# A change to a kernel

A Trainium2 kernel in raw Bass. Each change is traced through the code before it is run; then its result is given, and at the end why.

## The inputs

From the reference program:

~~~python
kernel_name = 'mk_gnn_resnorm_d1_gnn_r8_5285e3'
~~~

The reference program's inputs, by name, type and shape:

~~~text
x: float32 [6250, 128]
src: int32 [200000]
dst: int32 [200000]
L0_gnn_W1: float32 [128, 128]
L0_gnn_b1: float32 [128]
L0_gnn_g1: float32 [128]
L0_gnn_bt1: float32 [128]
L0_gnn_We1: float32 [256, 128]
L0_gnn_be1: float32 [128]
L0_gnn_We2: float32 [128, 1]
L0_gnn_be2: float32 [1]
L0_gnn_Wn1: float32 [128, 128]
L0_gnn_bn1: float32 [128]
L0_gnn_Wn2: float32 [128, 1]
L0_gnn_bn2: float32 [1]
L0_gnn_Wg: float32 [256, 128]
L0_gnn_bg: float32 [128]
L0_gnn_g2: float32 [128]
L0_gnn_bt2: float32 [128]
~~~

## The kernel

This version passes the check below. Parts that the changes do not touch are left out, as marked.

~~~python
import concourse.bass as bass
from concourse import mybir
from contextlib import ExitStack
def gnn_layer(nc, x, src, dst, W1, b1, g1, bt1, We1, be1, We2, be2, Wg, bg, g2, bt2, out):
    f32, bf16, i32, u32 = mybir.dt.float32, mybir.dt.bfloat16, mybir.dt.int32, mybir.dt.uint32
    ALU, ACT, AX = mybir.AluOpType, mybir.ActivationFunctionType, mybir.AxisListType.X
    ds = bass.ds
    P = 128
    EPS = 1e-5
    N, D = x.shape
    E = src.shape[0]
    BLOCKS = -(-N // P)
    LAST = N - (BLOCKS - 1) * P
    STEP = 7
    STEPS = BLOCKS // STEP
    assert D == P and STEPS * STEP == BLOCKS and 96 < LAST < P
    BIG = P * BLOCKS - 1
    W = STEP * D
# ... lines 19 to 25 stand in the diff
    RW = 2048
    RT, RG = RW // P, RW // GE
    ROWS = GROUPS * GE // RW
    FULL = E // RW
    REST = E - FULL * RW
    assert ROWS * RW == GROUPS * GE and 96 < ROWS <= P and FULL == ROWS - 1 and REST
    STAGED = HALF * TILES
# ... lines 33 to 38 stand in the diff
    with ctx:
        def sb(name, shape, dt=f32):
            return ctx.enter_context(nc.sbuf_tensor(name, shape, dt))
        def sem(name):
            return ctx.enter_context(nc.semaphore(name))
        table = nc.dram_tensor("node_table", [BLOCKS * P, 2 * D], f32)
        b_table = nc.dram_tensor("b_table", [NODES, 3 * D], bf16)
        first_dram = nc.dram_tensor("first_dram", [1, GROUPS], f32)
        x_all = sb("x_all", [P, BLOCKS, D])
        h_all = sb("h_all", [P, BLOCKS, D])
        hT_all = sb("hT_all", [P, BLOCKS * P])
        aggrT = sb("aggrT", [P, NODES])
        a_all = aggrT[:, 0:BLOCKS * D].rearrange("p (b f) -> p b f", f=D)
        src_idx = sb("src_idx", [P, EDGE_TILES + SLOTS * TILES], i32)
        dst_in = sb("dst_in", [P, EDGE_TILES])
        region = sb("region", [P, SLOTS * TILES * 2 * D])
        src_rows = region[0:ROWS, 0:RW].bitcast(i32)
        dst_rows = region[0:ROWS, RW:2 * RW].bitcast(i32)
# ... lines 57 to 62 stand in the diff
        onehotT = sb("onehotT", [P, 2, TILES, P], bf16)
        weighted = sb("weighted", [P, 2, TILES, P])
        score = sb("score", [P, 2, TILES])
# ... lines 66 to 79 stand in the diff
        shifts = sb("shifts", [P, BLOCKS + 1])
        eps = sb("eps", [P, 1])
# ... lines 82 to 89 stand in the diff
        first_int = sb("first_int", [P, RG], i32)
        span_int = sb("span_int", [P, RG], i32)
        first_row = sb("first_row", [1, LAG + GROUPS + B_AHEAD], i32)
        more_row = sb("more_row", [1, GROUPS], i32)
        most_more = sb("most_more", [1, 1], i32)
# ... lines 95 to 105 stand in the diff
        iota = psum[:, 6 * BANK:6 * BANK + P]
        x_in = [sem(f"x_in{i}") for i in range(STEPS)]
        x_ready = sem("x_ready")
        src_loaded = sem("src_loaded")
        dst_loaded = sem("dst_loaded")
        params_in = sem("params_in")
        pads_set = sem("pads_set")
# ... lines 113 to 115 left out
        src_cast = sem("src_cast")
        dst_cast = sem("dst_cast")
        cols_T = sem("cols_T")
        cols_out = sem("cols_out")
        extremes_set = sem("extremes_set")
        first_set = sem("first_set")
        span_set = sem("span_set")
# ... lines 123 to 126 left out
        local_set = sem("local_set")
        xT_psum = sem("xT_psum")
        xT_set = sem("xT_set")
        pre_psum = sem("pre_psum")
        pre_set = sem("pre_set")
        stats_set = sem("stats_set")
# ... lines 133 to 158 stand in the diff
        gathered = [sem(f"gathered{i}") for i in range(SLOTS)]
        b_loaded = [sem(f"b_loaded{i}") for i in range(WINDOWS)]
        groups_ready = sem("groups_ready")
# ... lines 162 to 170 left out
        weighted_set = sem("weighted_set")
        sum_psum = sem("sum_psum")
        aggr_set = sem("aggr_set")
# ... lines 174 to 195 stand in the diff
            return t.rearrange("p (b f) -> p b f", f=D)
        def ring_a(slot):
            return ring[:, slot * TILES:(slot + 1) * TILES, 0:D]
        def counts(eng, r):
            held = {k: eng.snap(r * SLOTS + (k + LEAD), min_val=1, max_val=GROUPS + LEAD) for k in range(-4, SLOTS)}
# ... lines 201 to 230 left out
        def add_sums(eng, i, first):
            return eng.tensor_tensor(aggrT[:, ds(first, P)], aggrT[:, ds(first, P)], ps_sum[i], ALU.add)
        block = ctx.enter_context(nc.Block())
        @block.sync
        def _(sp):
            x_blocks = x[0:(BLOCKS - 1) * P, :].rearrange("(b p) f -> p b f", p=P)
            for i in range(STEPS):
# ... lines 238 to 244 stand in the diff
                sp.sem_inc(x_ready, 1)
            sp.wait_ge(first_set, 2)
            sp.dma_start(first_row[0:1, LAG:LAG + GROUPS], first_int[0:ROWS, :]).then_inc(rows_in, 16)
            sp.dma_start(first_dram[0:1, :].rearrange("o (p g) -> (o p) g", g=RG), least[0:ROWS, :]).then_inc(bc_moved, 16)
            sp.wait_ge(span_set, 1)
            sp.dma_start(more_row[0:1, :], span_int[0:ROWS, :]).then_inc(rows_in, 16)
# ... lines 251 to 265 stand in the diff
            for i in range(STEPS):
                sp.wait_ge(lo_set, i + 1)
                sp.dma_start(b_tab[:, i * STEP:(i + 1) * STEP], b_parts[:, i % 2]).then_inc(b_stored[i % 2], 16)
            def load_window(group, window):
                first = sp.value_load(first_row[0:1, ds(group + LAG, 1)], min_val=0, max_val=BIG)
                sp.dma_start(b_window[:, window, :, :], b_table[ds(first, P), :].rearrange("p (k f) -> p k f", k=3)).then_inc(b_loaded[window], 16)
# ... lines 272 to 278 left out
            with sp.Fori(0, ROUNDS) as r:
                at = counts(sp, r)
                for k in range(SLOTS):
                    sp.wait_ge(gathered[k], (r + 1) * (16 * TILES))
                    sp.sem_inc(groups_ready, 1)
                    if k % HALF == HALF - 1:
# ... lines 285 to 291 stand in the diff
            for half in range(2):
                sp.wait_ge(idx_staged[half], 16 * (ROUNDS + 1))
            for j in range(WINDOWS):
                sp.wait_ge(b_loaded[j], 16 * (GROUPS // WINDOWS + (j < B_AHEAD)))
            sp.wait_ge(more_set, 1)
            any_more = sp.value_load(most_more[0:1, 0:1], min_val=0, max_val=BLOCKS)
            with sp.If(any_more > 0):
                sp.wait_ge(edges_done, 1)
                done = sp.alloc_register("sp_done")
                sp.reg_mov(done, 1)
                sp.sem_inc(more["aggr"], 1)
                with sp.Fori(0, GROUPS) as g:
                    n = sp.snap(done, min_val=1, max_val=GROUPS * BLOCKS)
                    sp.wait_ge(more["aggr"], n)
                    sp.dma_start(idx_stage[:, 0, 0:TILES], src_idx[:, ds(g * TILES, TILES)]).then_inc(more["staged"], 16)
                    first = sp.value_load(first_row[0:1, ds(g + LAG, 1)], min_val=0, max_val=BIG)
# ... lines 308 to 315 left out
            with sp.Fori(0, STEPS - 1) as i:
                sp.wait_ge(out_set, i + 1)
                sp.dma_start(steps(out_blocks, i), steps(h_all, i)).then_inc(stored, 16)
            sp.wait_ge(out_set, STEPS)
            sp.dma_start(out_blocks[:, (STEPS - 1) * STEP:BLOCKS - 1, :], h_all[:, (STEPS - 1) * STEP:BLOCKS - 1, :]).then_inc(stored, 16)
            sp.dma_start(out[(BLOCKS - 1) * P:N, :], h_all[0:LAST, BLOCKS - 1, :]).then_inc(stored, 16)
            sp.wait_ge(stored, 16 * (STEPS + 1))
        @block.gpsimd
        def _(pool):
            pool.memset(src_idx[:, EDGE_TILES:], 0).then_inc(consts_set, 1)
            pool.memset(ident[:, :], 0.0).then_inc(consts_zeroed, 1)
            pool.memset(eps[:, :], EPS).then_inc(consts_set, 1)
            pool.iota(iota_sb[:, :], pattern=[[1, P]], base=0, channel_multiplier=0,
                      allow_small_or_imprecise_dtypes=True).then_inc(consts_set, 1)
            pool.iota(shifts[:, :], pattern=[[P, BLOCKS + 1]], base=0, channel_multiplier=0,
                      allow_small_or_imprecise_dtypes=True).then_inc(consts_set, 1)
            pool.wait_ge(consts_zeroed, 1)
            pool.affine_select(out=ident[:, :], in_=ident[:, :], compare_op=ALU.not_equal, fill=1.0,
                               base=0, pattern=[[-1, P]], channel_multiplier=1).then_inc(consts_set, 1)
# ... lines 335 to 344 stand in the diff
                    if k % HALF == 0:
                        pool.wait_ge(idx_staged[half], (r + 1) * 16)
                    pool.wait_ge(slots_free, r * SLOTS + (k + 1))
                    pool.sem_inc(pool_turn, 1)
                    for t in range(TILES):
                        pool.indirect_dma_start(
                            out=ring[:, k * TILES + t, :], out_offset=None, in_=table[:, :],
# ... lines 352 to 355 left out
            with pool.If(any_more > 0):
                with pool.Fori(0, GROUPS) as g:
                    pool.wait_ge(more["staged"], (g + 1) * 16)
                    pool.sem_inc(pool_turn, 1)
                    for t in range(TILES):
                        pool.indirect_dma_start(
# ... lines 362 to 367 stand in the diff
            act.dma_start(b1_bc[:, :], b1.rearrange("(o f) -> o f", o=1).to_broadcast([P, D])).then_inc(first_params_in, 16)
            act.wait_ge(pads_set, 2)
# ... lines 370 to 377 stand in the diff
            act.dma_start(wg_sb[:, :, :], Wg.rearrange("(c k) f -> k c f", c=2)).then_inc(params_in, 16)
# ... lines 379 to 421 stand in the diff
            act.sem_inc(weighted_set, LEAD - 2)
            def weigh_group(at, k):
                act.wait_ge(score_set, at(k))
                sigmoid_score(act, k % 2).then_inc(weight_set, 1)
                act.wait_ge(weight_set, at(k))
                act.wait_ge(sum_psum, at(k - 2))
                weigh(act, k % 2, k % 4).then_inc(weighted_set, 1)
            with act.Fori(0, ROUNDS) as r:
                at = counts(act, r)
                for k in range(SLOTS):
                    act.wait_ge(onehotT_psum, at(k))
                    act.wait_ge(z_psum, at(k - 2))
                    act.activation(onehotT[:, k % 2], ps_onehotT[k % 2], ACT.Copy).then_inc(onehotT_set, 1)
# ... lines 435 to 438 left out
            with act.If(any_more > 0):
                done = act.alloc_register("act_done")
                act.reg_mov(done, 1)
                with act.Fori(0, GROUPS) as g:
                    last = act.value_load(last_window[0:1, ds(g, 1)], min_val=2, max_val=BLOCKS)
                    with act.Fori(1, last) as w:
                        n = act.snap(done, min_val=1, max_val=GROUPS * BLOCKS)
                        act.wait_ge(more["onehotT_psum"], n)
                        act.activation(onehotT[:, 0], ps_onehotT[0], ACT.Copy).then_inc(more["onehotT"], 1)
                        act.wait_ge(more["score"], n)
                        sigmoid_score(act, 0).then_inc(more["weight"], 1)
                        act.wait_ge(more["weight"], n)
# ... lines 451 to 519 stand in the diff
            pe.wait_ge(edge_ready, 1)
            def sum_group(at, k):
                pe.wait_ge(weighted_set, at(k))
                pe.wait_ge(aggr_set, at(k - 2))
                sum_rows(pe, k % 2, k % SLOTS).then_inc(sum_psum, 1)
            with pe.Fori(0, ROUNDS) as r:
                at = counts(pe, r)
                loaded = [pe.snap((r * 2 + j + 1) * 16, min_val=16, max_val=32 * ROUNDS) for j in range(2)]
                for k in range(SLOTS):
                    pe.wait_ge(onehot_set, at(k))
                    pe.wait_ge(onehotT_set, at(k - 2))
                    transpose_onehot(pe, k % 4, k % 2).then_inc(onehotT_psum, 1)
                    sum_group(at, k - 2)
                    pe.wait_ge(score_set, at(k - 2))
                    pe.wait_ge(b_loaded[k % WINDOWS], loaded[k // WINDOWS])
                    pe.wait_ge(onehotT_set, at(k))
# ... lines 536 to 540 left out
            with pe.If(any_more > 0):
                done = pe.alloc_register("pe_done")
                pe.reg_mov(done, 1)
                with pe.Fori(0, GROUPS) as g:
                    last = pe.value_load(last_window[0:1, ds(g, 1)], min_val=2, max_val=BLOCKS)
                    with pe.Fori(1, last) as w:
                        n = pe.snap(done, min_val=1, max_val=GROUPS * BLOCKS)
                        pe.wait_ge(more["onehot"], n)
                        transpose_onehot(pe, 0, 0).then_inc(more["onehotT_psum"], 1)
                        pe.wait_ge(more["onehotT"], n)
                        pe.wait_ge(more["b_loaded"], n * 16)
                        spread_b(pe, 0, 0).then_inc(more["z_psum"], 1)
# ... lines 553 to 653 stand in the diff
                dve.wait_ge(z_psum, at(k))
                add_a(dve, k % 2, k % SLOTS).then_inc(z_added, 1)
                dve.wait_ge(z_added, at(k))
                score_edges(dve, k % 2).then_inc(score_set, 1)
            def add_group(at, k, group):
                first = dve.value_load(first_row[0:1, ds(group + LAG, 1)], min_val=0, max_val=BIG)
                dve.wait_ge(sum_psum, at(k))
                dve.wait_ge(aggr_set, at(k - 1))
                add_sums(dve, k % 2, first).then_inc(aggr_set, 1)
            with dve.Fori(0, ROUNDS) as r:
                at = counts(dve, r)
                for k in range(SLOTS):
                    dve.wait_ge(weighted_set, at(k - 4))
                    spread_onehot(dve, dst_in[:, ds(r * (SLOTS * TILES) + k * TILES, TILES)], onehot[:, k % 4]).then_inc(onehot_set, 1)
# ... lines 668 to 676 left out
            with dve.If(any_more > 0):
                done = dve.alloc_register("dve_done")
                dve.reg_mov(done, 1)
                with dve.Fori(0, GROUPS) as g:
                    first = dve.value_load(first_row[0:1, ds(g + LAG, 1)], min_val=0, max_val=BIG)
                    last = dve.value_load(last_window[0:1, ds(g, 1)], min_val=2, max_val=BLOCKS)
                    with dve.Fori(1, last) as w:
                        n = dve.snap(done, min_val=1, max_val=GROUPS * BLOCKS)
                        dve.tensor_scalar(shifted[:, :], dst_in[:, ds(g * TILES, TILES)], shifts[:, ds(w, 1)], None, ALU.subtract).then_inc(more["shifted"], 1)
# ... lines 686 to 688 left out
                        dve.wait_ge(more["gathered"], (g + 1) * (16 * TILES))
# ... lines 690 to 692 left out
                        dve.wait_ge(more["sum_psum"], n)
                        at_node = dve.snap((first + w * P).with_bounds(min_val=0, max_val=BIG + P))
                        add_sums(dve, 0, at_node).then_inc(more["aggr"], 1)
# ... lines 696 to 733 stand in the diff
    import numpy as _np
    import concourse.bacc as _bacc
# ... lines 736 to 747 left out
~~~

## The check

Each version is built for the chip and then run in the instruction-level simulator with its race detector on. The run must end, and the outputs must be finite and agree with the reference within bounds. A version can fail by a data race, a semaphore race, a deadlock, NaN or inf, wrong values, a read of memory that it has not written, or a refusal by the build. The simulator fills memory that was never written with NaN and refuses most reads of bytes that still belong to an earlier tile. The race detector takes semaphore waits and drains, with what follows from them, as order. Queue order serves between TensorE's matmuls and transposes, except in the row-tile case below; on another engine it does not order a compute instruction's write after an earlier compute instruction's read, whatever the distance. It also counts as data races, when nothing orders them, two engines on one PSUM bank and 32-partition quadrant, reads included; two matmuls from different row tiles of one tiling mode into one bank and quadrant; and two Pool instructions in which different Q7 cores both read or both write the same 16 partitions, the cores being counted from each operand's start partition. A wait on an engine's compute instruction covers its earlier compute instructions. Most reads of SBUF or PSUM bytes last written under another tensor's name are refused, padding included.

## Change 1, to the kernel above

~~~diff
--- before.py
+++ after.py
@@ -19,7 +19,7 @@
     TILES = 4
     SLOTS = 8
     HALF = SLOTS // 2
-    AHEAD = 4
+    AHEAD = 6
     GE = TILES * P
     GROUPS = -(-E // (GE * SLOTS)) * SLOTS
     ROUNDS = GROUPS // SLOTS
@@ -33,6 +33,7 @@
     EDGE_TILES = GROUPS * TILES
     WINDOWS = 4
     B_AHEAD = 3
+    SPLIT = 5
     LAG = 2
     NODES = (BLOCKS + 2) * P
     ctx = ExitStack()
@@ -57,6 +58,7 @@
         src_rows_f = region[0:ROWS, 2 * RW:3 * RW]
         dst_rows_f = region[0:ROWS, 3 * RW:4 * RW]
         ring = region[:, :].rearrange("p (t f) -> p t f", f=2 * D)
+        gates = region[:, 0:BLOCKS * P]
         idx_stage = sb("idx_stage", [P, 2, STAGED], i32)
         b_window = sb("b_window", [P, WINDOWS, 3, D], bf16)
         onehot = sb("onehot", [P, 4, TILES, P], bf16)
@@ -66,14 +68,14 @@
         weight = sb("weight", [P, 2, TILES])
         relu_dot = sb("relu_dot", [P, 2, TILES, D], bf16)
         shifted = sb("shifted", [P, TILES])
-        tmp = sb("tmp", [P, W])
+        xT = sb("xT", [P, 2, W])
         b_f = sb("b_f", [P, 2, W])
         b_parts = sb("b_parts", [P, 2, STEP, 3, D], bf16)
-        gate = sb("gate", [P, W])
         stats = sb("stats", [P, 2, STEP, 6])
         mv = sb("mv", [P, BLOCKS, 2])
         sd = sb("sd", [P, BLOCKS])
         rstd = sb("rstd", [P, BLOCKS])
+        shift = sb("shift", [P, BLOCKS])
         ident = sb("ident", [P, P])
         ident_bf = sb("ident_bf", [P, P], bf16)
         iota_sb = sb("iota_sb", [P, P])
@@ -82,8 +84,8 @@
         w1_sb = sb("w1_sb", [P, D])
         we1_sb = sb("we1_sb", [P, 2 * D])
         wg_sb = sb("wg_sb", [P, 2, D])
-        b1_bc, g1_bc, bt1_bc, be1_bc, we2_bc, bg_bc, g2_bc, bt2_bc = (
-            sb(n, [P, D]) for n in ("b1_bc", "g1_bc", "bt1_bc", "be1_bc", "we2_bc", "bg_bc", "g2_bc", "bt2_bc"))
+        b1_bc, be1_bc, we2_bc, g2_bc, bt2_bc = (sb(n, [P, D]) for n in ("b1_bc", "be1_bc", "we2_bc", "g2_bc", "bt2_bc"))
+        g1_col, bt1_col, bg_col = (sb(n, [P, 1]) for n in ("g1_col", "bt1_col", "bg_col"))
         be2_bc = sb("be2_bc", [P, 1])
         least = sb("least", [P, RG])
         greatest = sb("greatest", [P, RG])
@@ -95,11 +97,11 @@
         last_window = sb("last_window", [1, GROUPS], i32)
         first_bc = sb("first_bc", [P, GROUPS])
         psum = ctx.enter_context(nc.psum_tensor("psum", [P, 4096], f32))
-        ps_x = psum[:, 0:W]
-        ps_h = psum[:, 1024:1024 + W]
-        ps_a = psum[:, 2048:2048 + W]
-        ps_b = psum[:, 3072:3072 + W]
         BANK = 512
+        ps_pair = [psum[:, 2 * i * BANK:2 * i * BANK + W] for i in range(4)]
+        ps_x, ps_pre, ps_a, ps_h = ps_pair
+        ps_b = [ps_pair[3], ps_pair[2]]
+        ps_gate, ps_mix = ps_pair[0:2], ps_pair[2:4]
         ps_onehotT = [psum[:, i * BANK:(i + 1) * BANK].bitcast(bf16)[:, 0:GE].rearrange("p (t n) -> p t n", n=P) for i in range(2)]
         ps_z = [psum[:, (2 + i) * BANK:(3 + i) * BANK].rearrange("p (t f) -> p t f", f=D) for i in range(2)]
         ps_sum = [psum[:, (4 + i) * BANK:(4 + i) * BANK + P] for i in range(2)]
@@ -133,26 +135,27 @@
         mv_set = sem("mv_set")
         sd_set = sem("sd_set")
         rstd_set = sem("rstd_set")
-        centred = sem("centred")
+        shift_set = sem("shift_set")
         normed = sem("normed")
+        normedT_psum = sem("normedT_psum")
+        hT_set = sem("hT_set")
+        h_psum = sem("h_psum")
         h_set = sem("h_set")
-        hT_psum = sem("hT_psum")
-        hT_set = sem("hT_set")
         a_psum = sem("a_psum")
+        a_set = sem("a_set")
         b_psum = sem("b_psum")
-        a_set = sem("a_set")
-        b_set = sem("b_set")
         table_stored = sem("table_stored")
         hi_set = sem("hi_set")
         rest1_set = sem("rest1_set")
         mid_set = sem("mid_set")
         lo_set = sem("lo_set")
+        aggr_begun = sem("aggr_begun")
+        wsum_set = sem("wsum_set")
         edge_ready = sem("edge_ready")
         edges_done = sem("edges_done")
         all_done = sem("all_done")
         b_padded = sem("b_padded")
         b_stored = [sem(f"b_stored{i}") for i in range(2)]
-        aggr_psum = sem("aggr_psum")
         first_params_in = sem("first_params_in")
         xb_set = sem("xb_set")
         idx_staged = [sem(f"idx_staged{i}") for i in range(2)]
@@ -174,22 +177,32 @@
         more = {n: sem("more_" + n) for n in ("staged", "gathered", "b_loaded", "shifted", "onehot", "onehotT_psum", "onehotT",
                                               "z_psum", "z_added", "score", "weight", "weighted", "sum_psum", "aggr")}
         gate_psum = sem("gate_psum")
-        gate_in = sem("gate_in")
         gate_set = sem("gate_set")
-        diff_set = sem("diff_set")
         gated = sem("gated")
+        gated_psum = sem("gated_psum")
         mixed = sem("mixed")
         mv2_set = sem("mv2_set")
         sd2_set = sem("sd2_set")
+        shift2_set = sem("shift2_set")
+        normed2 = sem("normed2")
+        scaled2 = sem("scaled2")
         y_set = sem("y_set")
         mv3_set = sem("mv3_set")
         sd3_set = sem("sd3_set")
+        shift3_set = sem("shift3_set")
         out_set = sem("out_set")
         stored = sem("stored")
         LEAD = 5
         PARAMS = 10
         def steps(t, i):
             return t[:, ds(i * STEP, STEP)]
+        def at_step(t, i):
+            return t[:, i * STEP:(i + 1) * STEP]
+        def columns(t, i):
+            return t[:, i * W:(i + 1) * W]
+        def list_columns(n):
+            q = n % 4
+            return psum[:, BANK * q:BANK * q + 4 * ROWS].rearrange("q (j p) -> q j p", j=4)
         def step_bc(v):
             return v[:, :].unsqueeze(1).to_broadcast([P, STEP, D])
         def grid(t):
@@ -238,7 +251,7 @@
                 n = STEP if i < STEPS - 1 else STEP - 1
                 sp.dma_start(x_all[:, i * STEP:i * STEP + n, :],
                              x_blocks[:, i * STEP:i * STEP + n, :]).then_inc(x_in[i], 16)
-            sp.wait_ge(pads_set, 5)
+            sp.wait_ge(pads_set, 4)
             sp.dma_start(x_all[0:LAST, BLOCKS - 1, :], x[(BLOCKS - 1) * P:N, :]).then_inc(x_in[STEPS - 1], 16)
             for i in range(STEPS):
                 sp.wait_ge(x_in[i], 16 if i < STEPS - 1 else 32)
@@ -251,15 +264,19 @@
             sp.wait_ge(bc_moved, 16)
             sp.dma_start(first_bc[:, :], first_dram[0:1, :].to_broadcast([P, GROUPS])).then_inc(bc_in, 16)
             tab = table[:, :].rearrange("(b p) f -> p b f", p=P)
-            with sp.Fori(0, STEPS) as i:
+            def store_table(i):
                 sp.wait_ge(h_set, i + 1)
                 sp.dma_start(steps(tab, i)[:, :, D:2 * D], steps(h_all, i)).then_inc(table_stored, 16)
                 sp.wait_ge(a_set, i + 1)
                 sp.dma_start(steps(tab, i)[:, :, 0:D], steps(a_all, i)).then_inc(table_stored, 16)
-            sp.wait_ge(cols_out, 8)
+            with sp.Fori(0, STEPS - 1) as i:
+                store_table(i)
+            sp.wait_ge(cols_out, 4)
             for half in range(2):
                 sp.dma_start(idx_stage[:, half, :], src_idx[:, half * STAGED:(half + 1) * STAGED]).then_inc(idx_staged[half], 16)
             sp.sem_inc(slots_free, AHEAD)
+            store_table(STEPS - 1)
+            sp.wait_ge(pads_set, 5)
             for i in range(2):
                 sp.dma_start(b_table[(BLOCKS + i) * P:(BLOCKS + i + 1) * P, :].rearrange("p (k f) -> p k f", k=3), onehot[:, i, 0:3, :]).then_inc(b_padded, 16)
             b_tab = b_table[0:BLOCKS * P, :].rearrange("(b p) (k f) -> p b k f", p=P, k=3)
@@ -285,7 +302,7 @@
                         half = k // HALF
                         sp.dma_start(idx_stage[:, half, :],
                                      src_idx[:, ds((r + 1) * (SLOTS * TILES) + half * STAGED, STAGED)]).then_inc(idx_staged[half], 16)
-                    sp.wait_ge(sum_psum, at(k - AHEAD))
+                    sp.wait_ge(sum_psum, at(k + AHEAD - SLOTS))
                     sp.sem_inc(slots_free, 1)
                     sp.wait_ge(z_psum, at(k - 1))
                     load_window(r * SLOTS + (k + B_AHEAD), (k + B_AHEAD) % WINDOWS)
@@ -335,10 +352,11 @@
             pool.wait_ge(src_loaded, 32)
             pool.tensor_copy(src_rows_f, src_rows).then_inc(src_cast, 1)
             pool.wait_ge(params_in, 16 * PARAMS)
-            pool.wait_ge(xT_psum, STEPS)
             with pool.Fori(0, STEPS) as i:
+                pool.wait_ge(xT_psum, i + 1)
                 pool.tensor_tensor(steps(x_all, i), steps(x_all, i), step_bc(bt2_bc), ALU.add).then_inc(xb_set, 1)
             pool.wait_ge(table_stored, 32 * STEPS)
+            pool.wait_ge(cols_T, 8)
             with pool.Fori(0, ROUNDS) as r:
                 for k in range(SLOTS):
                     half, c = k // HALF, (k % HALF) * TILES
@@ -362,6 +380,10 @@
                             out=ring[:, t, :], out_offset=None, in_=table[:, :],
                             in_offset=bass.IndirectOffsetOnAxis(ap=idx_stage[:, 0, t:t + 1].bitcast(u32), axis=0),
                         ).then_inc(more["gathered"], 16)
+            pool.wait_ge(xb_set, STEPS)
+            with pool.Fori(0, STEPS) as i:
+                pool.wait_ge(scaled2, i + 1)
+                pool.tensor_tensor(steps(h_all, i), steps(h_all, i), steps(x_all, i), ALU.add).then_inc(y_set, 1)
         @block.scalar
         def _(act):
             act.dma_start(w1_sb[:, :], W1[:, :]).then_inc(first_params_in, 16)
@@ -370,8 +392,9 @@
             for rows, edges, loaded in ((dst_rows, dst, dst_loaded), (src_rows, src, src_loaded)):
                 act.dma_start(rows[0:FULL, :], edges[0:FULL * RW].rearrange("(p e) -> p e", e=RW)).then_inc(loaded, 16)
                 act.dma_start(rows[FULL:ROWS, 0:REST], edges[FULL * RW:E].rearrange("(p e) -> p e", p=1)).then_inc(loaded, 16)
-            for dst_bc, v in ((g1_bc, g1), (bt1_bc, bt1), (be1_bc, be1), (we2_bc, We2.rearrange("f o -> (f o)")),
-                              (bg_bc, bg), (g2_bc, g2), (bt2_bc, bt2), (be2_bc, be2)):
+            for col, v in ((g1_col, g1), (bt1_col, bt1), (bg_col, bg)):
+                act.dma_start(col[:, :], v.rearrange("(f o) -> f o", o=1)).then_inc(params_in, 16)
+            for dst_bc, v in ((be1_bc, be1), (we2_bc, We2.rearrange("f o -> (f o)")), (g2_bc, g2), (bt2_bc, bt2), (be2_bc, be2)):
                 n = v.shape[0]
                 act.dma_start(dst_bc[:, :], v.rearrange("(o f) -> o f", o=1).to_broadcast([P, n])).then_inc(params_in, 16)
             act.dma_start(we1_sb[:, :].rearrange("k (c f) -> k c f", c=2), We1.rearrange("(c k) f -> k c f", c=2)).then_inc(params_in, 16)
@@ -379,43 +402,50 @@
             act.preload_act_table(ACT.Sqrt)
             act.wait_ge(consts_set, 5)
             act.activation(ident_bf[:, :], ident[:, :], ACT.Copy).then_inc(ident_bf_set, 1)
-            act.wait_ge(dst_loaded, 32)
-            act.activation(dst_rows_f, dst_rows, ACT.Copy).then_inc(dst_cast, 1)
-            for n in range(8):
-                rows, q = n // 4, n % 4
-                act.wait_ge(cols_T, n + 1)
-                ps = psum[:, 512 * n:512 * n + 4 * ROWS].rearrange("q (j p) -> q j p", j=4)
-                col = (dst_in[:, :] if rows == 0 else src_idx[:, 0:EDGE_TILES]).rearrange("q (p j) -> q j p", j=RT)
-                act.activation(col[:, 4 * q:4 * q + 4, :], ps, ACT.Copy).then_inc(cols_out, 1)
-            with act.Fori(0, STEPS) as i:
+            def xT_out(i):
                 act.wait_ge(xT_psum, i + 1)
-                act.activation(tmp[:, :], ps_x, ACT.Copy).then_inc(xT_set, 1)
-            act.wait_ge(mv_set, STEPS)
-            act.activation(sd[:, :], mv[:, :, 1], ACT.Sqrt, bias=eps[:, 0:1]).then_inc(sd_set, 1)
-            def relu_h(i, n):
-                act.wait_ge(normed, n)
-                act.activation(steps(h_all, i), steps(h_all, i), ACT.Relu).then_inc(h_set, 1)
-            def hT_out(i, n):
-                act.wait_ge(hT_psum, n)
-                act.activation(hT_all[:, ds(i * W, W)], ps_x, ACT.Copy).then_inc(hT_set, 1)
-            def a_out(i, n):
-                act.wait_ge(a_psum, n)
-                act.activation(steps(a_all, i), grid(ps_a), ACT.Copy).then_inc(a_set, 1)
-            relu_h(0, 1)
-            hT_out(0, 1)
-            with act.Fori(0, STEPS - 1) as i:
-                relu_h(i + 1, i + 2)
-                a_out(i, i + 1)
-                hT_out(i + 1, i + 2)
-            a_out(STEPS - 1, STEPS)
+                act.activation(xT[:, i % 2, :], ps_x, ACT.Copy).then_inc(xT_set, 1)
+            def deviations(b0, b1):
+                return act.activation(sd[:, b0:b1], mv[:, b0:b1, 1], ACT.Sqrt, bias=eps[:, 0:1])
+            def normalise(i):
+                for b in range(i * STEP, (i + 1) * STEP):
+                    last = act.activation(h_all[:, b, :], h_all[:, b, :], ACT.Identity, bias=shift[:, b:b + 1], scale=rstd[:, b:b + 1])
+                return last
+            xT_out(0)
+            for turn in range(STEPS + 2):
+                i = turn - 2
+                if i >= 0:
+                    act.wait_ge(params_in, 16 * PARAMS)
+                    act.wait_ge(normedT_psum, i + 1)
+                    act.activation(columns(hT_all, i), ps_h, ACT.Relu, bias=bt1_col[:, 0:1], scale=g1_col[:, 0:1]).then_inc(hT_set, 1)
+                if turn + 1 < STEPS:
+                    xT_out(turn + 1)
+                if 1 <= turn <= STEPS:
+                    act.wait_ge(shift_set, turn)
+                    normalise(turn - 1).then_inc(normed, 1)
+                if i >= 0:
+                    act.wait_ge(h_psum, i + 1)
+                    act.activation(at_step(h_all, i), grid(ps_h), ACT.Copy).then_inc(h_set, 1)
+                if turn < STEPS:
+                    act.wait_ge(mv_set, turn + 1)
+                    deviations(turn * STEP, (turn + 1) * STEP).then_inc(sd_set, 1)
+                if turn == 3:
+                    act.wait_ge(dst_loaded, 32)
+                    act.activation(dst_rows_f, dst_rows, ACT.Copy).then_inc(dst_cast, 1)
+            def middle(i):
+                act.wait_ge(rest1_set, i + 1)
+                act.activation(b_parts[:, i % 2, :, 1, :], grid(b_f[:, i % 2, :]), ACT.Copy).then_inc(mid_set, 1)
             for i in range(STEPS):
-                b_step = grid(b_f[:, i % 2, :])
-                act.wait_ge(b_set, i + 1)
+                act.wait_ge(b_psum, i + 1)
                 if i >= 2:
                     act.wait_ge(b_stored[i % 2], 16 * (i // 2))
-                act.activation(b_parts[:, i % 2, :, 0, :], b_step, ACT.Copy).then_inc(hi_set, 1)
-                act.wait_ge(rest1_set, i + 1)
-                act.activation(b_parts[:, i % 2, :, 1, :], b_step, ACT.Copy).then_inc(mid_set, 1)
+                act.activation(b_parts[:, i % 2, :, 0, :], grid(ps_b[i % 2]), ACT.Copy).then_inc(hi_set, 1)
+                if i:
+                    middle(i - 1)
+            middle(STEPS - 1)
+            act.wait_ge(table_stored, 32 * STEPS)
+            with act.Fori(0, STEPS) as i:
+                act.activation(aggrT[:, ds(i * W, W)], hT_all[:, ds(i * W, W)], ACT.Copy, scale=-1.0).then_inc(aggr_begun, 1)
             act.preload_act_table(ACT.Sigmoid)
             act.sem_inc(onehotT_set, LEAD - 1)
             act.sem_inc(weight_set, LEAD - 2)
@@ -451,69 +481,100 @@
                         weigh(act, 0, 0).then_inc(more["weighted"], 1)
                         act.reg_add(done, done, 1)
             for i in range(STEPS):
-                act.wait_ge(gate_in, i + 1)
-                if i:
-                    act.wait_ge(gated, i)
-                act.activation(gate[:, :], ps_a, ACT.Sigmoid).then_inc(gate_set, 1)
-            act.wait_ge(mv2_set, STEPS)
-            act.activation(sd[:, :], mv[:, :, 1], ACT.Sqrt, bias=eps[:, 0:1]).then_inc(sd2_set, 1)
-            act.wait_ge(mv3_set, STEPS)
-            act.activation(sd[:, :], mv[:, :, 1], ACT.Sqrt, bias=eps[:, 0:1]).then_inc(sd3_set, 1)
+                act.wait_ge(gate_psum, i + 1)
+                act.activation(columns(gates, i), ps_gate[i % 2], ACT.Sigmoid, bias=bg_col[:, 0:1]).then_inc(gate_set, 1)
+            act.wait_ge(mv2_set, SPLIT)
+            deviations(0, SPLIT * STEP).then_inc(sd2_set, 1)
+            for turn in range(STEPS + 2):
+                if turn == 1:
+                    act.wait_ge(mv2_set, STEPS)
+                    deviations(SPLIT * STEP, BLOCKS).then_inc(sd2_set, 1)
+                if turn < STEPS:
+                    act.wait_ge(shift2_set, 1 if turn < SPLIT else 2)
+                    normalise(turn).then_inc(normed2, 1)
+                if turn >= 2:
+                    act.wait_ge(shift3_set, turn - 1)
+                    normalise(turn - 2).then_inc(out_set, 1)
+                if 1 <= turn <= STEPS:
+                    act.wait_ge(mv3_set, turn)
+                    deviations((turn - 1) * STEP, turn * STEP).then_inc(sd3_set, 1)
         @block.tensor
         def _(pe):
             pe.wait_ge(consts_set, 5)
             pe.wait_ge(ident_bf_set, 1)
-            for n in range(8):
-                pe.wait_ge(dst_cast if n < 4 else src_cast, 1)
-                rows = dst_rows_f if n < 4 else src_rows_f
+            def transpose_list(n):
+                rows = src_rows_f if n < 4 else dst_rows_f
                 for j in range(4):
                     c = (4 * (n % 4) + j) * P
-                    last = pe.transpose(psum[:, BANK * n + j * ROWS:BANK * n + (j + 1) * ROWS], rows[:, c:c + P], ident[0:ROWS, 0:ROWS])
-                last.then_inc(cols_T, 1)
-            def transpose_x(i, n):
-                pe.wait_ge(x_ready, n)
-                if n != 1:
-                    pe.wait_ge(xT_set, n - 1)
+                    last = pe.transpose(list_columns(n)[:, j, :], rows[:, c:c + P], ident[0:ROWS, 0:ROWS])
+                return last
+            def transpose_x(i):
+                pe.wait_ge(x_ready, i + 1)
+                if i:
+                    pe.wait_ge(xT_set, i)
                 for t in range(STEP):
                     last = pe.transpose(ps_x[:, t * P:(t + 1) * P], x_all[:, i * STEP + t, :], ident[:, :])
                 last.then_inc(xT_psum, 1)
-            def product_x(i, n):
-                pe.wait_ge(xT_set, n)
-                if n != 1:
-                    pe.wait_ge(pre_set, n - 1)
+            def product_x(i):
+                pe.wait_ge(xT_set, i + 1)
+                if i:
+                    pe.wait_ge(pre_set, i)
                 for t in range(STEP):
-                    last = pe.matmul(ps_h[:, t * P:(t + 1) * P], tmp[:, t * P:(t + 1) * P], w1_sb[:, :], start=True, stop=True)
+                    last = pe.matmul(ps_pre[:, t * P:(t + 1) * P], xT[:, i % 2, t * P:(t + 1) * P], w1_sb[:, :], start=True, stop=True)
                 last.then_inc(pre_psum, 1)
-            pe.wait_ge(cols_out, 8)
+            def transpose_normed(i):
+                pe.wait_ge(normed, i + 1)
+                if i:
+                    pe.wait_ge(h_set, i)
+                for t in range(STEP):
+                    last = pe.transpose(ps_h[:, t * P:(t + 1) * P], h_all[:, i * STEP + t, :], ident[:, :])
+                last.then_inc(normedT_psum, 1)
+            def transpose_h(i):
+                pe.wait_ge(hT_set, i + 1)
+                for t in range(STEP):
+                    b = i * STEP + t
+                    last = pe.transpose(ps_h[:, t * P:(t + 1) * P], hT_all[:, b * P:(b + 1) * P], ident[:, :])
+                last.then_inc(h_psum, 1)
+            def product_h(i, ps, half):
+                for t in range(STEP):
+                    b = i * STEP + t
+                    last = pe.matmul(ps[:, t * D:(t + 1) * D], hT_all[:, b * P:(b + 1) * P], we1_sb[:, half * D:(half + 1) * D], start=True, stop=True)
+                return last
+            transpose_x(0)
             pe.wait_ge(first_params_in, 32)
+            for turn in range(STEPS + 2):
+                i = turn - 2
+                if i >= 0:
+                    transpose_normed(i)
+                if turn + 1 < STEPS:
+                    transpose_x(turn + 1)
+                if turn < STEPS:
+                    product_x(turn)
+                if turn == STEPS:
+                    pe.wait_ge(src_cast, 1)
+                    pe.wait_ge(pre_set, STEPS)
+                    for n in range(4):
+                        transpose_list(n).then_inc(cols_T, 1)
+                if turn == STEPS + 1:
+                    pe.wait_ge(dst_cast, 1)
+                    for n in range(4, 8):
+                        pe.wait_ge(cols_out, n - 3)
+                        transpose_list(n).then_inc(cols_T, 1)
+                if i >= 0:
+                    transpose_h(i)
+                    if i:
+                        pe.wait_ge(a_set, i)
+                    else:
+                        pe.wait_ge(params_in, 16 * PARAMS)
+                    product_h(i, ps_a, 0).then_inc(a_psum, 1)
             for i in range(STEPS):
-                transpose_x(i, i + 1)
-                product_x(i, i + 1)
-            def transpose_h(i, n):
-                pe.wait_ge(h_set, n)
-                if n != 1:
-                    pe.wait_ge(hT_set, n - 1)
-                for t in range(STEP):
-                    last = pe.transpose(ps_x[:, t * P:(t + 1) * P], h_all[:, i * STEP + t, :], ident[:, :])
-                last.then_inc(hT_psum, 1)
-            def product_h(i, ps, half):
-                for t in range(i * STEP, (i + 1) * STEP):
-                    c = t - i * STEP
-                    last = pe.matmul(ps[:, c * D:(c + 1) * D], hT_all[:, t * P:(t + 1) * P], we1_sb[:, half * D:(half + 1) * D], start=True, stop=True)
-                return last
-            pe.wait_ge(params_in, 16 * PARAMS)
-            transpose_h(0, 1)
-            for i in range(STEPS):
-                if i + 1 < STEPS:
-                    transpose_h(i + 1, i + 2)
-                pe.wait_ge(hT_set, i + 1)
-                if i:
-                    pe.wait_ge(a_set, i)
-                product_h(i, ps_a, 0).then_inc(a_psum, 1)
-            for i in range(STEPS):
-                if i:
-                    pe.wait_ge(b_set, i)
-                product_h(i, ps_b, 1).then_inc(b_psum, 1)
+                if i == 0:
+                    pe.wait_ge(h_set, STEPS)
+                elif i == 1:
+                    pe.wait_ge(a_set, STEPS)
+                else:
+                    pe.wait_ge(rest1_set, i - 1)
+                product_h(i, ps_b[i % 2], 1).then_inc(b_psum, 1)
             pe.sem_inc(onehotT_psum, LEAD - 1)
             pe.sem_inc(z_psum, LEAD - 1)
             pe.sem_inc(sum_psum, LEAD - 3)
@@ -553,101 +614,111 @@
                         pe.wait_ge(more["weighted"], n)
                         sum_rows(pe, 0, 0).then_inc(more["sum_psum"], 1)
                         pe.reg_add(done, done, 1)
-            pe.wait_ge(all_done, 1)
-            for i in range(STEPS):
-                if i:
-                    pe.wait_ge(diff_set, i)
+            def transpose_gated(i):
+                pe.wait_ge(gated, i + 1)
+                if i >= 2:
+                    pe.wait_ge(mixed, i - 1)
                 for t in range(STEP):
                     b = i * STEP + t
-                    last = pe.transpose(ps_x[:, t * P:(t + 1) * P], aggrT[:, b * P:(b + 1) * P], ident[:, :])
-                last.then_inc(aggr_psum, 1)
+                    last = pe.transpose(ps_mix[i % 2][:, t * P:(t + 1) * P], gates[:, b * P:(b + 1) * P], ident[:, :])
+                last.then_inc(gated_psum, 1)
+            pe.wait_ge(all_done, 1)
+            pe.wait_ge(wsum_set, 1)
+            for i in range(STEPS):
+                if i >= 2:
+                    pe.wait_ge(gate_set, i - 1)
+                for c, n in ((0, BANK), (BANK, W - BANK)):
+                    cols = slice(i * W + c, i * W + c + n)
+                    pe.matmul(ps_gate[i % 2][:, c:c + n], wg_sb[:, 0, :], hT_all[:, cols], start=True, stop=False)
+                    last = pe.matmul(ps_gate[i % 2][:, c:c + n], wg_sb[:, 1, :], aggrT[:, cols], start=False, stop=True)
+                last.then_inc(gate_psum, 1)
                 if i:
-                    pe.wait_ge(gate_set, i)
-                for t in range(STEP):
-                    b = i * STEP + t
-                    pe.matmul(ps_a[:, t * D:(t + 1) * D], hT_all[:, b * P:(b + 1) * P], wg_sb[:, 0, :], start=True, stop=False)
-                    last = pe.matmul(ps_a[:, t * D:(t + 1) * D], aggrT[:, b * P:(b + 1) * P], wg_sb[:, 1, :], start=False, stop=True)
-                last.then_inc(gate_psum, 1)
+                    transpose_gated(i - 1)
+            transpose_gated(STEPS - 1)
         @block.vector
         def _(dve):
+            dve.memset(dst_rows[96:ROWS, :], BIG).then_inc(pads_set, 1)
             dve.memset(src_rows[96:ROWS, :], 0).then_inc(pads_set, 1)
-            dve.memset(dst_rows[96:ROWS, :], BIG).then_inc(pads_set, 1)
             dve.memset(x_all[96:P, BLOCKS - 1, :], 0.0).then_inc(pads_set, 1)
+            dve.memset(first_row[:, :], 0).then_inc(pads_set, 1)
             dve.memset(onehot[:, :, :, :], 0.0).then_inc(pads_set, 1)
             dve.memset(weighted[:, :, :, :], 0.0)
-            dve.memset(first_row[:, :], 0).then_inc(pads_set, 1)
-            dve.wait_ge(dst_loaded, 32)
-            by_group = dst_rows.rearrange("p (g e) -> p g e", e=GE)
-            dve.tensor_reduce(least[0:ROWS, :], by_group, AX, ALU.min).then_inc(first_set, 1)
-            dve.tensor_reduce(greatest[0:ROWS, :], by_group, AX, ALU.max).then_inc(extremes_set, 1)
-            dve.wait_ge(extremes_set, 1)
-            dve.tensor_copy(first_int[0:ROWS, :], least[0:ROWS, :]).then_inc(first_set, 1)
-            dve.tensor_tensor(span_int[0:ROWS, :], greatest[0:ROWS, :], least[0:ROWS, :], ALU.subtract).then_inc(span_set, 1)
-            def statistics(t, i, done, n):
+            def statistics(i, done, n):
                 for c in range(STEP):
-                    last = dve.bn_stats(stats[:, n % 2, c, :], t[:, i * STEP + c, :])
+                    last = dve.bn_stats(stats[:, n % 2, c, :], h_all[:, i * STEP + c, :])
                 last.then_inc(stats_set, 1)
                 dve.wait_ge(stats_set, n + 1)
                 for c in range(STEP):
                     last = dve.bn_aggr(mv[:, i * STEP + c, :], stats[:, n % 2, c, :])
                 last.then_inc(done, 1)
-            def normalise(t, i, scale_bc, shift, n, done):
-                blocks = range(i * STEP, (i + 1) * STEP)
-                for b in blocks:
-                    last = dve.scalar_tensor_tensor(t[:, b, :], t[:, b, :], mv[:, b, 0:1], scale_bc[:, :], ALU.subtract, ALU.mult)
-                last.then_inc(centred, 1)
-                dve.wait_ge(centred, n)
-                for b in blocks:
-                    last = dve.scalar_tensor_tensor(t[:, b, :], t[:, b, :], rstd[:, b:b + 1], shift(b), ALU.mult, ALU.add)
-                last.then_inc(done, 1)
-            def at_step(t, i):
-                return t[:, i * STEP:(i + 1) * STEP]
+            def reciprocals(b0, b1, done, n):
+                dve.reciprocal(rstd[:, b0:b1], sd[:, b0:b1]).then_inc(rstd_set, 1)
+                dve.wait_ge(rstd_set, n + 1)
+                dve.scalar_tensor_tensor(shift[:, b0:b1], mv[:, b0:b1, 0], -1.0, rstd[:, b0:b1], ALU.mult, ALU.mult).then_inc(done, 1)
+            def copy_list(n):
+                q = n % 4
+                dve.wait_ge(cols_T, n + 1)
+                cols = (src_idx[:, 0:EDGE_TILES] if n < 4 else dst_in[:, :]).rearrange("q (p j) -> q j p", j=RT)[:, 4 * q:4 * q + 4, :]
+                if n < 4:
+                    return dve.tensor_copy(cols, list_columns(n))
+                first = first_bc[:, :].rearrange("q (p g) -> q g p", g=RG)[:, q:q + 1, :]
+                return dve.tensor_tensor(cols, list_columns(n), first.to_broadcast([P, 4, ROWS]), ALU.subtract)
             dve.wait_ge(first_params_in, 32)
-            for i in range(STEPS):
-                dve.wait_ge(pre_psum, i + 1)
-                dve.tensor_tensor(at_step(h_all, i), grid(ps_h), step_bc(b1_bc), ALU.add).then_inc(pre_set, 1)
-                dve.wait_ge(pre_set, i + 1)
-                statistics(h_all, i, mv_set, i)
-            dve.wait_ge(params_in, 16 * PARAMS)
-            dve.wait_ge(sd_set, 1)
-            dve.reciprocal(rstd[:, :], sd[:, :]).then_inc(rstd_set, 1)
-            dve.wait_ge(rstd_set, 1)
-            for i in range(STEPS):
-                normalise(h_all, i, g1_bc, lambda b: bt1_bc[:, :], i + 1, normed)
-            dve.wait_ge(cols_out, 8)
+            for turn in range(STEPS + 2):
+                i = turn - 2
+                if turn < STEPS:
+                    dve.wait_ge(pre_psum, turn + 1)
+                    dve.tensor_tensor(at_step(h_all, turn), grid(ps_pre), step_bc(b1_bc), ALU.add).then_inc(pre_set, 1)
+                    dve.wait_ge(pre_set, turn + 1)
+                    statistics(turn, mv_set, turn)
+                if turn == 2:
+                    dve.wait_ge(dst_loaded, 32)
+                    by_group = dst_rows.rearrange("p (g e) -> p g e", e=GE)
+                    dve.tensor_reduce(least[0:ROWS, :], by_group, AX, ALU.min).then_inc(first_set, 1)
+                    dve.tensor_reduce(greatest[0:ROWS, :], by_group, AX, ALU.max).then_inc(extremes_set, 1)
+                    dve.wait_ge(extremes_set, 1)
+                    dve.tensor_copy(first_int[0:ROWS, :], least[0:ROWS, :]).then_inc(first_set, 1)
+                    dve.tensor_tensor(span_int[0:ROWS, :], greatest[0:ROWS, :], least[0:ROWS, :], ALU.subtract).then_inc(span_set, 1)
+                    dve.wait_ge(params_in, 16 * PARAMS)
+                if turn == STEPS:
+                    for n in range(4):
+                        copy_list(n).then_inc(cols_out, 1)
+                if i >= 0:
+                    dve.wait_ge(a_psum, i + 1)
+                    dve.tensor_tensor(at_step(a_all, i), grid(ps_a), step_bc(be1_bc), ALU.add).then_inc(a_set, 1)
+                if turn < STEPS:
+                    dve.wait_ge(sd_set, turn + 1)
+                    reciprocals(turn * STEP, (turn + 1) * STEP, shift_set, turn)
             dve.wait_ge(bc_in, 16)
-            by_tile = dst_in[:, :].rearrange("p (g t) -> p g t", t=TILES)
-            dve.tensor_tensor(by_tile, by_tile, first_bc[:, :].unsqueeze(2).to_broadcast([P, GROUPS, TILES]), ALU.subtract).then_inc(local_set, 1)
+            for n in range(4, 8):
+                copy_list(n).then_inc(cols_out, 1)
             dve.wait_ge(rows_in, 32)
             dve.tensor_scalar(more_row[:, :], more_row[:, :], 7, None, ALU.arith_shift_right).then_inc(local_set, 1)
-            dve.wait_ge(local_set, 2)
+            dve.wait_ge(local_set, 1)
             dve.tensor_reduce(most_more[:, :], more_row[:, :], AX, ALU.max)
             dve.tensor_scalar(last_window[:, :], more_row[:, :], 1.0, 1.0, ALU.max, ALU.add).then_inc(more_set, 1)
-            def b_out(i):
-                dve.wait_ge(b_psum, i + 1)
-                dve.tensor_tensor(grid(b_f[:, i % 2, :]), grid(ps_b), step_bc(be1_bc), ALU.add).then_inc(b_set, 1)
-            b_out(0)
+            dve.tensor_tensor(wg_sb[:, 0, :], wg_sb[:, 0, :], wg_sb[:, 1, :], ALU.add).then_inc(wsum_set, 1)
+            dve.memset(ring[:, (SLOTS - LAG) * TILES:, :], 0.0)
+            def low(i):
+                dve.wait_ge(mid_set, i + 1)
+                dve.tensor_tensor(b_parts[:, i % 2, :, 2, :], grid(b_f[:, i % 2, :]), b_parts[:, i % 2, :, 1, :], ALU.subtract).then_inc(lo_set, 1)
             for i in range(STEPS):
-                b_step = grid(b_f[:, i % 2, :])
-                if i + 1 < STEPS:
-                    if i:
-                        dve.wait_ge(lo_set, i)
-                    b_out(i + 1)
                 dve.wait_ge(hi_set, i + 1)
-                dve.tensor_tensor(b_step, b_step, b_parts[:, i % 2, :, 0, :], ALU.subtract).then_inc(rest1_set, 1)
-                dve.wait_ge(mid_set, i + 1)
-                dve.tensor_tensor(b_parts[:, i % 2, :, 2, :], b_step, b_parts[:, i % 2, :, 1, :], ALU.subtract).then_inc(lo_set, 1)
-            dve.wait_ge(table_stored, 32 * STEPS)
-            dve.memset(aggrT[:, :], 0.0)
-            dve.memset(ring[:, (SLOTS - LAG) * TILES:, :], 0.0)
+                if i >= 2:
+                    dve.wait_ge(lo_set, i - 1)
+                dve.tensor_tensor(grid(b_f[:, i % 2, :]), grid(ps_b[i % 2]), b_parts[:, i % 2, :, 0, :], ALU.subtract).then_inc(rest1_set, 1)
+                if i:
+                    low(i - 1)
+            low(STEPS - 1)
+            dve.memset(aggrT[:, BLOCKS * P:], 0.0)
             dve.memset(ps_z[1], 0.0)
             dve.wait_ge(consts_set, 5)
-            dve.wait_ge(b_set, STEPS)
             dve.tensor_copy(iota, iota_sb[:, :]).then_inc(edge_ready, 1)
             dve.wait_ge(edge_ready, 1)
             dve.sem_inc(onehot_set, LEAD - 1)
             dve.sem_inc(z_added, LEAD - 2)
             dve.sem_inc(score_set, LEAD - 2)
+            dve.wait_ge(aggr_begun, STEPS)
             dve.sem_inc(aggr_set, LEAD - 3)
             def score_group(at, k):
                 dve.wait_ge(groups_ready, at(k))
@@ -696,38 +767,33 @@
                         dve.wait_ge(more["aggr"], n + 1)
                         dve.reg_add(done, done, 1)
             dve.sem_inc(all_done, 1)
+            def mix(i):
+                dve.wait_ge(gated_psum, i + 1)
+                dve.tensor_tensor(at_step(h_all, i), at_step(h_all, i), grid(ps_mix[i % 2]), ALU.add).then_inc(mixed, 1)
+                dve.wait_ge(mixed, i + 1)
+                statistics(i, mv2_set, STEPS + i)
             for i in range(STEPS):
-                dve.wait_ge(aggr_psum, i + 1)
+                dve.wait_ge(gate_set, i + 1)
+                dve.tensor_tensor(columns(gates, i), columns(gates, i), columns(aggrT, i), ALU.mult).then_inc(gated, 1)
                 if i:
-                    dve.wait_ge(mixed, i)
-                dve.tensor_tensor(grid(tmp[:, :]), grid(ps_x), at_step(h_all, i), ALU.subtract).then_inc(diff_set, 1)
-                dve.wait_ge(gate_psum, i + 1)
-                dve.tensor_tensor(grid(ps_a), grid(ps_a), step_bc(bg_bc), ALU.add).then_inc(gate_in, 1)
-                if i:
-                    statistics(h_all, i - 1, mv2_set, STEPS + i - 1)
-                dve.wait_ge(diff_set, i + 1)
-                dve.wait_ge(gate_set, i + 1)
-                dve.tensor_tensor(tmp[:, :], tmp[:, :], gate[:, :], ALU.mult).then_inc(gated, 1)
-                dve.wait_ge(gated, i + 1)
-                dve.tensor_tensor(at_step(h_all, i), grid(tmp[:, :]), at_step(h_all, i), ALU.add).then_inc(mixed, 1)
-            dve.wait_ge(mixed, STEPS)
-            statistics(h_all, STEPS - 1, mv2_set, 2 * STEPS - 1)
+                    mix(i - 1)
             dve.wait_ge(sd2_set, 1)
-            dve.reciprocal(rstd[:, :], sd[:, :]).then_inc(rstd_set, 1)
-            dve.wait_ge(rstd_set, 2)
-            dve.wait_ge(xb_set, STEPS)
-            for i in range(STEPS):
-                normalise(h_all, i, g2_bc, lambda b: x_all[:, b, :], STEPS + i + 1, y_set)
-            for i in range(STEPS):
-                dve.wait_ge(y_set, i + 1)
-                statistics(h_all, i, mv3_set, 2 * STEPS + i)
-            dve.wait_ge(sd3_set, 1)
-            dve.reciprocal(rstd[:, :], sd[:, :]).then_inc(rstd_set, 1)
-            dve.wait_ge(rstd_set, 3)
-            for i in range(STEPS):
-                for b in range(i * STEP, (i + 1) * STEP):
-                    last = dve.tensor_scalar(h_all[:, b, :], h_all[:, b, :], mv[:, b, 0:1], rstd[:, b:b + 1], ALU.subtract, ALU.mult)
-                last.then_inc(out_set, 1)
+            reciprocals(0, SPLIT * STEP, shift2_set, STEPS)
+            mix(STEPS - 1)
+            dve.wait_ge(sd2_set, 2)
+            reciprocals(SPLIT * STEP, BLOCKS, shift2_set, STEPS + 1)
+            dve.wait_ge(params_in, 16 * PARAMS)
+            for turn in range(STEPS + 2):
+                if turn < STEPS:
+                    dve.wait_ge(normed2, turn + 1)
+                    dve.tensor_tensor(at_step(h_all, turn), at_step(h_all, turn), step_bc(g2_bc), ALU.mult).then_inc(scaled2, 1)
+                if turn >= 2:
+                    i = turn - 2
+                    dve.wait_ge(sd3_set, i + 1)
+                    reciprocals(i * STEP, (i + 1) * STEP, shift3_set, STEPS + 2 + i)
+                if 1 <= turn <= STEPS:
+                    dve.wait_ge(y_set, turn)
+                    statistics(turn - 1, mv3_set, 2 * STEPS + turn - 1)
 _INS = ["x", "src", "dst", "L0_gnn_W1", "L0_gnn_b1", "L0_gnn_g1", "L0_gnn_bt1", "L0_gnn_We1", "L0_gnn_be1", "L0_gnn_We2",
         "L0_gnn_be2", "L0_gnn_Wg", "L0_gnn_bg", "L0_gnn_g2", "L0_gnn_bt2"]
 def kernel(**inputs):
~~~

### Trace

1. Hunks in order.
   - `AHEAD` 4→6; `SPLIT=5`; `gates` aliases `region[:, 0:BLOCKS*P]`.
   - `tmp` and `gate` leave, `xT` (two halves) and `shift` enter; three broadcasts become `[P,1]` columns.
   - PSUM becomes four pairs (banks 0-1, 2-3, 4-5, 6-7), with `list_columns` in banks 0-3. Semaphores are renamed.
   - SP: pads wait 5→4, last `store_table` after the index staging, `cols_out` 8→4, free wait `at(k + AHEAD - SLOTS)`.
   - Pool: x add per step, `cols_T` 8 wait, final residual add.
   - ACT, PE, DVE: phase one is pipelined by turns. The b split reads PSUM, `aggrT` starts at -hT, gating runs in feature layout, and the final norms are pipelined.

2. Sizes. `STEP=7`, `SPLIT=5` and `96 < ROWS` fit BLOCKS=49, STEPS=7, ROWS=98, GROUPS=392, which are taken as sample numbers. `gates` needs 6272 columns of 8192. `xT` costs what `tmp` plus `gate` cost, and three 512-byte broadcasts shrink to 4 bytes each, so SBUF shrinks. Each pair uses 896 of 1024 columns; a list bank holds 392 of 512.

3. Parameters. The DMAs are 3 columns, 5 broadcasts, We1 and Wg: 10, which equals `PARAMS`.

4. Phase one, x side. Could ACT overwrite `xT[:, 0]` for step 2 while PE still multiplies step 0? `xT_out(2)` waits `xT_psum` 3, and `transpose_x(2)` follows `product_x(0)` in PE order. Matmuls complete in order, so that increment covers the product. `ps_x` is guarded by `xT_set`, `ps_pre` by `pre_set`.

5. Statistics chain. DVE waits `pre_set`, runs bn_stats, waits `stats_set` n+1, aggregates. ACT waits `mv_set`, DVE waits `sd_set`, then `rstd_set` n+1 before `shift = -mean*rstd`. ACT waits `shift_set` and computes x*rstd+shift. Half `n % 2` of `stats` is rewritten at n+2; the DVE wait on `stats_set` for n+2, in step n+1, covers `bn_aggr` n, so this write after read has an edge.

6. h side. `transpose_normed(i)` waits `normed` i+1 and `h_set` i. ACT applies g1 and bt1 per partition, right for a transposed tile, then Relu. `transpose_h` waits `hT_set` before rewriting `ps_h`, and ACT copies back after `h_psum`. Each ps_h write follows the read before it.

7. Is there a cycle in the turns? Turn t on PE needs `normed` t-1 and `xT_set` t+1, both from ACT turn t-1 (the first from `normalise(t-2)`). ACT turn t needs `normedT_psum` t-1, `xT_psum` t+2, `shift_set` t (DVE turn t-1), `h_psum` t-1, `mv_set` t+1. DVE needs `pre_psum` t+1, `a_psum` t-1, `sd_set` t+1. PE's `hT_set` t-1 is the first thing ACT does. Turns 0, 4 and 8 all proceed.

8. Edge lists. At turn 7 PE waits `src_cast` and `pre_set` 7, so banks 2-3 are drained; banks 0-1 were drained by `xT_set` 7. The second set n=4..7 waits `cols_out` 1..4, supplied at DVE turn 7 before DVE's `a_psum` wait. SP's wait of 4 matches the four source copies. For destinations, `first_bc` viewed as q g p gives group 4p+q for j in 4q..4q+3, the right group. One PSUM input and one SBUF input is legal on VectorE.

9. Removed waits: the subtraction formerly incremented `local_set`, so the count drops from 2 to 1. The remaining increment follows the list copies on DVE and its wait covers `dst_in` for later readers. SP's pads wait of 4 covers x_all and `first_row`; the onehot memset is fifth and SP waits 5 before storing it to `b_table`.

10. b split. PE enters banks 6-7 after `h_set` 7, banks 4-5 after `a_set` 7, then after `rest1_set` i-1. DVE waits `hi_set` before reading the pair ACT read, so no bank is shared in time. `b_f` is rewritten after `lo_set` i-1; `b_parts` high waits `b_stored` 16*(i//2): 16, 16, 32, 32, 48. The chain hi→rest→mid→lo runs one step behind without a cycle. be1 moved into a, so the sum a+b+be1 holds.

11. Ring. The memset moved ahead of the table wait. It covers columns 6144..8191, exactly `dst_rows_f`, whose last reader is transpose 7; DVE waited `cols_T` 8. Pool's gathers also wait `cols_T` 8. With AHEAD 6, SP's k=0 frees slot 6 after `sum_psum` at(-2)=3, the sum of pseudo-group -2 held in slot 6. Slot k-2 is freed after sum k-2 in general. Does this lag block? Sum k-2 needs onehot k and score k-2, and SP has already announced group k; the window for k-1 was requested at k-4. Part of the DVE loop is left out; its printed waits close no cycle. SP's second grant for slot k comes after it passed `gathered[k]`.

12. Accumulator. `a_all` lies in `aggrT`; ACT writes -hT after `table_stored` 224 = 14×16. DVE waits `aggr_begun` 7 before priming `aggr_set`, and `edge_ready` covers the tail memset. With aggr-h stored, h@(Wg0+Wg1)+(aggr-h)@Wg1 equals the wanted gate input; `wsum_set` is waited by PE.

13. Gating. Matmuls of 512 and 384 columns stay in one bank each. `ps_gate` reuse waits `gate_set` i-1, `ps_mix` reuse waits `mixed` i-1, `gates` multiply waits `gate_set`, transposes wait `gated`. `gates` overwrites the ring only after `all_done`, behind the final sums. h+gate*(aggr-h) is right.

14. Final norms. `deviations(0,35)` waits `mv2_set` 5 while DVE writes mv of step 5: disjoint. ACT turn 1 waits `mv2_set` 7, which needs nothing more of ACT. In the last loop, could `reciprocals` overwrite rstd that `normalise` still reads? DVE had waited `normed2` for that step. sd of step 5 is rewritten at turn 6, after `shift2_set` 2. mv rewrite follows `sd2_set` and `normed2`. `rstd_set` waits run 8, 9, then 10..16; `stats_set` waits reach 21. Pool waits `scaled2`, adds x+bt2, DVE waits `y_set`, ACT waits `shift3_set`; SP waits `out_set`.

15. The onehot pad store is still issued before the `b_stored` DMAs; its own wait lies in lines left out. The chain of the `b_stored` waits on ACT, passed on by `hi_set` before the first `spread_onehot`, is unchanged.

16. Weighing: no fault follows from the printed lines. The riskiest access is the early refill of slot 6 with AHEAD 6, closed by `sp.wait_ge(sum_psum, at(k + AHEAD - SLOTS))`; next is the early ring memset, closed by `dve.wait_ge(cols_T, n + 1)` at n=7. The forecast is that the version will pass, with residual risk in unprinted lines.

Verdict before the run: it passes the check (chance of passing: 84 in 100).

### Result

The version passed the check.

## Why change 1 passed

A near version failed with a data race:

~~~text
RaceCondition: Single-core race (core 0)
READ(x_all) without proper synchronization with prior op WRITE(x_all) which is Pool instruction #13, but this READ is only synchronized with Pool instructions through #12.
Prior Instruction I-551 :  PL TensorTensor out=[dt.float32@x_all_set:R[Pool_tmp_558][[6272, 128], [1, 896]]] in=[dt.float32@x_all_set:R[Pool_tmp_558][[6272, 128], [1, 896]], dt.float32@bt2_bc_set:[[128, 128], [0, 7], [1, 128]]] op=AluOpType.add  update:S[xb_set]++1
[cut]
~~~

From that version to this one:

~~~diff
--- before.py
+++ after.py
@@ -381,4 +381,5 @@
                             in_offset=bass.IndirectOffsetOnAxis(ap=idx_stage[:, 0, t:t + 1].bitcast(u32), axis=0),
                         ).then_inc(more["gathered"], 16)
+            pool.wait_ge(xb_set, STEPS)
             with pool.Fori(0, STEPS) as i:
                 pool.wait_ge(scaled2, i + 1)
~~~

Hunk 13 moves the residual add to Pool, so Pool reads `x_all` bytes it wrote itself much earlier. The writer is `steps(x_all, i), step_bc(bt2_bc), ALU.add).then_inc(xb_set, 1)`; the reader is the final add of `steps(x_all, i)` into `h_all`. In the kernel before the change the reader was DVE, protected by `dve.wait_ge(xb_set, STEPS)`, which the change removes. `pool.wait_ge(xb_set, STEPS)` replaces it.

The near version lacks only that line. Its message names the write as I-551, the Pool add that updates `xb_set`, and says the read is synchronized only through Pool instruction #12, while the write is #13. The reader's instruction is cut, but in the printed code the only read of `x_all` that the missing wait can order after that write is the new Pool add, placed directly behind it. `scaled2` reports DVE's work on `h_all`, and the message shows that no chain covered #13.

The deciding rule comes from the check, whose order is waits, drains and what follows from them; the message shows Pool queue order did not serve. The Trainium skill's GPSIMD Engine Reference says consecutive Pool instructions are no barrier between Q7 cores, and describes staleness when a different core wrote the partitions. Here both operands use the same 128 partitions from the same start, so that page does not establish harm for this pair. The near version on a chip: not run.

The trace in hindsight. The forecast was right. Steps 4 to 14 carried it by following the PSUM pairs, the ring and the accumulator, but the access that broke in the near version was passed over. Step 14 says "Pool waits `scaled2`, adds x+bt2" and never mentions `xb_set`; step 16 ranks the slot 6 refill as riskiest instead. Recounted and holding: 10 parameter DMAs, 224 for `table_stored`, `b_stored` 16, 16, 32, 32, 48, `rstd_set` up to 16, `stats_set` up to 21. Step 11 rested partly on left-out DVE loop lines and step 15 on the left-out wait for the pad store. The pass settles both doubts for the simulator only.

To carry over. When a consumer moves to the engine that produced the data, check that the producer's semaphore wait moves with it; on Pool, an earlier place in the same queue did not count as order for this read after write.
